# A change to a kernel

A Trainium2 kernel in raw Bass. Each change is traced through the code before it is run; then its result is given, and at the end why.

## The inputs

The reference program's inputs, by name, type and shape:

~~~text
x: float32 [32, 100, 128]
ctx_1024: float32 [32, 1444, 128]
mask_BxS2_bf1: bool [32, 1444]
g_xattn: float32 [2]
g_ffn: float32 [2]
L0_xattn_Wq1: float32 [128, 128]
L0_xattn_Wk1: float32 [128, 128]
L0_xattn_Wv1: float32 [128, 128]
L0_xattn_Wq2: float32 [128, 128]
L0_xattn_Wk2: float32 [128, 128]
L0_xattn_Wv2: float32 [128, 128]
L0_xattn_fc1_w: float32 [128, 128]
L0_xattn_fc1_b: float32 [128]
L0_xattn_fc2_w: float32 [128, 128]
L0_xattn_fc2_b: float32 [128]
L0_xattn_ln1_g: float32 [128]
L0_xattn_ln1_b: float32 [128]
L0_xattn_ln2_g: float32 [128]
L0_xattn_ln2_b: float32 [128]
L0_xattn_ln3_g: float32 [128]
L0_xattn_ln3_b: float32 [128]
L0_ffn_w_gate: float32 [512, 128]
L0_ffn_w_up: float32 [512, 128]
L0_ffn_w_down: float32 [128, 512]
L1_xattn_Wq: float32 [128, 128]
L1_xattn_bq: float32 [128]
L1_xattn_Wk: float32 [128, 128]
L1_xattn_bk: float32 [128]
L1_xattn_Wv: float32 [128, 128]
L1_xattn_bv: float32 [128]
L1_xattn_Wo: float32 [128, 128]
L1_xattn_bo: float32 [128]
L1_ffn_Wq: float32 [128, 128]
L1_ffn_bq: float32 [128]
L1_ffn_Wk: float32 [128, 128]
L1_ffn_bk: float32 [128]
L1_ffn_Wv: float32 [128, 128]
L1_ffn_bv: float32 [128]
L1_ffn_Wo: float32 [128, 128]
L1_ffn_bo: float32 [128]
L1_ffn_gW: float32 [128, 8]
L1_ffn_gb: float32 [8]
L1_ffn_W1: float32 [8, 128, 256]
L1_ffn_b1: float32 [8, 256]
L1_ffn_W2: float32 [8, 256, 128]
L1_ffn_b2: float32 [8, 128]
L1_ffn_ln1_g: float32 [128]
L1_ffn_ln1_b: float32 [128]
L1_ffn_ln2_g: float32 [128]
L1_ffn_ln2_b: float32 [128]
~~~

## The kernel

This version passes the check below. Parts that the changes do not touch are left out, as marked.

~~~python
from contextlib import ExitStack
import concourse.bass as bass
from concourse import mybir
F32 = mybir.dt.float32
F32R = mybir.dt.float32r
BF16 = mybir.dt.bfloat16
U8 = mybir.dt.uint8
U32 = mybir.dt.uint32
ALU = mybir.AluOpType
ACT = mybir.ActivationFunctionType
AX = mybir.AxisListType
D = 128
T = 100
S = 1444
BATCH = 32
GROUP = 4
GROUPS = BATCH // GROUP
TG = GROUP * T
HEADS, HD = 16, 8
HG = 4
HQ = HEADS * T
KT = -(-S // D)
REST = S - (KT - 1) * D
CHUNK = 482
SPAD = 3 * CHUNK
# ... lines 26 to 28 left out
PAIRED = 2 * 2 * T
INNER = 512
EXPERTS, FF = 8, 256
FT = EXPERTS * FF // D
EPS = 1e-5
DK_SCALE = float(HD) ** -0.5
# ... lines 35 to 40 left out
PAIR = 2 * GROUP
PAIRS = BATCH // PAIR
A_NORMS, A_TURNS = 6, 5
C_NORMS, C_TURNS = 3, 3
A_LOADS = (3, 3, 2)
# ... lines 46 to 52 stand in the diff
WGATE = WSTACK + 4 * 96
WPACK = WGATE + EXPERTS
CNAMES = ["fc1", "xq", "xk", "xv0", "xv1", "fq", "fk", "fv"]
# ... lines 56 to 59 left out
RNAMES = ["ln1g", "ln1b", "ln2g", "ln2b", "ln3g", "ln3b", "fc2b", "xbo", "fbo", "fln1g", "fln1b", "fln2g", "fln2b"]
RROW = {n: i * D for i, n in enumerate(RNAMES)}
RGB = len(RNAMES) * D
# ... lines 63 to 76 stand in the diff
a_chain a_cleared a_out_ready a_rstd_ready a_tokT_ready a_tok_ready a_tok_turned a_var_ready aqT_psum
aqT_ready aq_ready att_free att_ready attx_psum b2_psum b_chain b_cleared big_loaded c_chain c_cleared
c_rstd_ready c_tokT_ready c_tok_ready c_tok_turned c_var_ready c_x_loaded c_x_used consts_loaded down_psum
# ... lines 80 to 83 left out
pT_psum pT_ready pen_ready0 pen_stored pt_ready pv_done q_ready qbd_ready qexp_ready quotient_ready rT_ready
r_psum rd_ready ring_drained ring_filled row_ready s1_psum s2_psum s2m_psum setup_chain sm1_ready st_psum
v1_psum v1_ready v_cleared wT_psum wT_ready w_ready wo_psum wsum_psum wsum_ready x1_stored x_loaded x_used
z1_psum z2T_psum z2T_ready z2_psum
""".split()
def build(nc, x, ctxn, ctxt, mask, wpack, cpack, rpack, kpack, w1, w2, b2, wgu, out):
    with ExitStack() as ctx:
        def sb(name, shape, dt=F32):
            return ctx.enter_context(nc.sbuf_tensor(name, shape, dt))
# ... lines 93 to 97 left out
        t.sem = {n: ctx.enter_context(nc.semaphore(n)) for n in SIGNALS}
# ... lines 99 to 102 left out
        t.psum = ctx.enter_context(nc.psum_tensor("psum", [D, 8, 512], F32))
# ... lines 104 to 106 left out
        att = dram("att_scratch", [D, BATCH * PAIRED])
        t.W = sb("W", [D, WPACK])
        t.C = sb("C", [D, CPACK])
        t.R = sb("R", [T, RPACK])
        t.K = sb("K", [D, KPACK])
        t.B2 = sb("B2", [EXPERTS, D])
        t.M12 = sb("M12", [D, 2 * D])
        t.wq_int = sb("wq_int", [D, 3 * INNER], BF16)
        t.wscale = sb("wscale", [D, 12])
# ... lines 116 to 120 left out
        t.ident = t.K[:, K_ID:K_ID + D]
        t.mask16 = t.K[:, K_M16:K_M16 + HEADS]
        t.mask4 = t.K[:, K_M4:K_M4 + HG]
# ... lines 124 to 129 left out
        def bank(b, rows=D, cols=512, at=0):
            return t.psum[0:rows, b, at:at + cols]
        def tok_bank(b):
            return t.psum[0:T, b, :].rearrange("p (j d) -> p j d", j=GROUP)
        def ts_(j, n=T):
            return slice(j * n, (j + 1) * n)
        def linker(dve, chain):
            state = {"n": 0, "base": 0}
            def link(ins, plain=False):
                state["n"] += 1
                ins.then_inc(chain, 1)
                dve.wait_ge(chain, state["base"] + state["n"])
                if plain:
                    nc.vector.memset(t.carrier[:, :], 0.0)
            return link, state
        t.w, t.col, t.row, t.bank, t.tok_bank, t.ts_, t.linker = w, col, row, bank, tok_bank, ts_, linker
# ... lines 146 to 149 left out
def setup(nc, t, mask, wpack, cpack, rpack, kpack, b2, wgu, pen_dram):
    with ExitStack() as ctx:
        sem, wscale = t.sem, t.wscale
# ... lines 153 to 182 left out
        def _(pe):
            mm = nc.tensor.matmul
            pe.wait_ge(sem["consts_loaded"], 112)
            for n, (a, b) in enumerate((("q1T", "k1T"), ("q2T", "k2T"))):
                mm(t.bank(n, D, D), t.w(a), t.w(b), start=True, stop=True).then_inc(sem["m_turn_psum"], 1)
            pe.wait_ge(sem["wsum_ready"], 1)
            pe.wait_ge(sem["ones_ready"], 1)
            mm(t.bank(2, D, 3), t.ones[:, :], wscale[:, 0:3], start=True, stop=True).then_inc(sem["wsum_psum"], 1)
        @block.vector
        def _(dve):
            v = nc.vector
            link, state = t.linker(dve, sem["setup_chain"])
            ts = v.tensor_scalar
            dve.wait_ge(sem["consts_loaded"], 112)
            wv = WRAW[:, :].rearrange("p (m c) -> p m c", m=3)
            v.tensor_reduce(wscale[:, 0:3], wv, AX.X, ALU.add, apply_absolute_value=True).then_inc(sem["wsum_ready"], 1)
# ... lines 199 to 201 left out
            ts(PENR[:, :], PEN[:, :], -1.0, any_key[:, :], ALU.add, ALU.mult).then_inc(sem["pen_ready0"], 1)
# ... lines 203 to 211 left out
def stage_a(nc, t, x, ctxn, ctxt, x1, h3t):
    with ExitStack() as ctx:
        def sb(name, shape, dt=F32):
            return ctx.enter_context(nc.sbuf_tensor("a_" + name, shape, dt))
        sem, psum, K, wscale, tanhs, ident = t.sem, t.psum, t.K, t.wscale, t.tanhs, t.ident
        w, col, row, bank, tok_bank = t.w, t.col, t.row, t.bank, t.tok_bank
# ... lines 218 to 225 left out
        RT = sb("RT", [D, 2, TG])
        AT = sb("AT", [D, 2, TG])
# ... lines 228 to 231 left out
        CN = sb("CN", [D, 3, KT, D])
        PJ = sb("PJ", [T, 2, SPAD])
        PTA = sb("PTA", [D, 2, KT, T])
        EG = sb("EG", [T, 2, INNER])
        AQ = sb("AQ", [T, 2, INNER])
        AQT = sb("AQT", [D, 2, TG], BF16)
# ... lines 238 to 250 left out
        def _(sp):
# ... lines 252 to 254 left out
            def load_ctx(i, m):
# ... lines 256 to 260 left out
                sp.dma_start(CN[0:REST, m % 3, KT - 1, :], src[(KT - 1) * D:S, :]).then_inc(t.a_cn_loaded[m % 3], 16)
            def pair(i, more):
                for m in range(3, PAIR):
                    sp.wait_ge(sem["z2T_psum"], i * PAIR + m - 2)
                    load_ctx(i, m)
                if more:
                    sp.wait_ge(sem["x_used"], 2 * i + 2)
                    load_x(i + 1)
                    sp.wait_ge(sem["z2T_psum"], (i + 1) * PAIR)
# ... lines 270 to 298 left out
        def _(act):
            with act.Fori(0, PAIRS) as i:
# ... lines 301 to 305 left out
                for h in range(2):
                    act.wait_ge(sem["r_psum"], 4 * i + h + 1)
                    nc.scalar.copy(RT[:, h, :], bank(4 * h + 1, D, TG)).then_inc(sem["rT_ready"], 1)
                for h in range(2):
                    act.wait_ge(sem["v1_psum"], 2 * i + h + 1)
                    nc.scalar.copy(VS[:, h, :, :], tok_bank(4 * h + 2)).then_inc(sem["v1_ready"], 1)
                for h in range(2):
                    act.wait_ge(sem["sm1_ready"], 2 * i + h + 1)
                    for j in range(GROUP):
                        e = nc.scalar.activation(E1[:, h, j, :], E1[:, h, j, :], ACT.Exp, scale=DK_SCALE,
                                                 bias=sm[:, h, 1, j:j + 1], accum_out=sm[:, h, 2, j:j + 1])
                    e.then_inc(sem["e1_ready"], 1)
                for h in range(2):
                    act.wait_ge(sem["e1T_psum"], 2 * i + h + 1)
                    nc.scalar.copy(E1T[:, h, :], bank(4 * h, T, TG)).then_inc(sem["e1T_ready"], 1)
                turned(1, HT)
                for h in range(2):
                    act.wait_ge(sem["r_psum"], 4 * i + 2 + h + 1)
                    nc.scalar.copy(RT[:, h, :], bank(4 * h + 1, D, TG)).then_inc(sem["rT_ready"], 1)
                def probabilities(m):
# ... lines 326 to 328 left out
                        act.wait_ge(sem["pT_psum"], (i * PAIR + m - 1) * 3)
                    nc.scalar.activation(PJ[:, m % 2, :].rearrange("p (c k) -> p c k", c=3),
                                         psum[0:T, 3 * (m % 2):3 * (m % 2) + 3, 0:CHUNK], ACT.Exp,
# ... lines 332 to 334 left out
                for m in range(PAIR):
                    n = i * PAIR + m
                    for r in range(3):
                        act.wait_ge(sem["pT_psum"], n * 3 + r + 1)
                        if r == 0 and m >= 2:
# ... lines 340 to 354 stand in the diff
                    nc.scalar.activation(RT[:, h, :], bank(4 * h + 2, D, TG), ACT.Relu, bias=col("fc1")).then_inc(sem["f1_ready"], 1)
                for h in range(2):
                    act.wait_ge(sem["a_tok_turned"], (i * A_TURNS + 3) * 2 + h + 1)
                    nc.scalar.activation(HQT[:, h, :], bank(4 * h, D, TG), ACT.Copy, bias=-ROUND).then_inc(sem["a_tokT_ready"], 1)
                def gate(m):
                    h, j = divmod(m, GROUP)
                    n = i * PAIR + m
                    act.wait_ge(sem["gu_psum"], n + 1)
# ... lines 363 to 369 stand in the diff
                    if m + 1 < PAIR:
                        gate(m + 1)
                    act.wait_ge(sem["aqT_psum"], i * PAIR + m + 1)
# ... lines 373 to 376 left out
                for h in range(2):
                    act.wait_ge(sem["a_tok_turned"], (i * A_TURNS + 4) * 2 + h + 1)
                    act.wait_ge(sem["h3t_stored"], 32 * i + 1)
                    nc.scalar.copy(HOUT[:, h, :], bank(4 * h + 1, D, TG)).then_inc(sem["a_tokT_ready"], 1)
        @block.tensor
        def _(pe):
            mm = nc.tensor.matmul
            with pe.Fori(0, PAIRS) as i:
# ... lines 385 to 392 left out
                def per_seq(b, lhsT, rhs, sig):
                    for j in range(GROUP):
                        m = mm(bank(b, T, D, j * D), lhsT[:, t.ts_(j)], rhs, start=True, stop=True)
                    m.then_inc(sem[sig], 1)
                turn(0, H)
                for h in range(2):
                    wait_turned(0, h)
                    mm(bank(4 * h + 1, D, TG), t.M12[:, 0:D], HT[:, h, :], start=True, stop=True).then_inc(sem["r_psum"], 1)
                    per_seq(4 * h + 2, HT[:, h, :], w("v1"), "v1_psum")
                for h in range(2):
                    pe.wait_ge(sem["rT_ready"], 4 * i + h + 1)
                    for j in range(GROUP):
                        m = mm(bank(4 * h + 3, T, T, j * T), RT[:, h, t.ts_(j)], HT[:, h, t.ts_(j)], start=True, stop=True)
                    m.then_inc(sem["s1_psum"], 1)
                for h in range(2):
                    pe.wait_ge(sem["len1_ready"], 2 * i + h + 1)
                    mm(bank(4 * h + 1, T, GROUP), t.ones[0:1, 0:T], len1[:, h, :], start=True, stop=True).then_inc(sem["len1_psum"], 1)
# ... lines 410 to 414 left out
                for h in range(2):
                    pe.wait_ge(sem["e1T_ready"], 2 * i + h + 1)
                    pe.wait_ge(sem["v1_ready"], 2 * i + h + 1)
                    for j in range(GROUP):
                        m = mm(bank(4 * h + 2, T, D, j * D), E1T[:, h, t.ts_(j)], VS[:, h, j, :], start=True, stop=True)
                    m.then_inc(sem["z1_psum"], 1)
                turn(1, Y)
                for h in range(2):
                    wait_turned(1, h)
                    mm(bank(4 * h + 1, D, TG), t.M12[:, D:2 * D], HT[:, h, :], start=True, stop=True).then_inc(sem["r_psum"], 1)
                def scores(m):
# ... lines 426 to 431 left out
                    for c in range(3):
                        x_ = mm(bank(3 * (m % 2) + c, T, CHUNK), RT[:, h, t.ts_(j)],
                                CT[:, m % 3, c * CHUNK:(c + 1) * CHUNK], start=True, stop=True)
                    x_.then_inc(sem["s2_psum"], 1)
                def cut(m):
                    pe.wait_ge(sem["row_ready"], i * PAIR + m + 1)
                    for c in range(3):
                        x_ = mm(bank(3 * (m % 2) + c, T, CHUNK), t.cut_row[:, 0:T],
                                prow[:, m % 2, c * CHUNK:(c + 1) * CHUNK], start=False, stop=True, skip_group_check=True)
                    x_.then_inc(sem["s2m_psum"], 1)
                scores(0)
                cut(0)
                for m in range(PAIR):
                    n = i * PAIR + m
                    if m + 1 < PAIR:
# ... lines 447 to 472 stand in the diff
                    wait_turned(2, h)
                    mm(bank(4 * h + 2, D, TG), w("fc1"), HT[:, h, :], start=True, stop=True).then_inc(sem["f1_psum"], 1)
# ... lines 475 to 478 left out
                def gate_up(m):
# ... lines 480 to 482 left out
                    b = GU[m % 2]
                    mm(bank(b, T), HQT[:, h, t.ts_(j)], t.wq_int[:, 0:INNER], start=True, stop=True)
                    mm(bank(b + 1, T), HQT[:, h, t.ts_(j)], t.wq_int[:, INNER:2 * INNER], start=True, stop=True)\
# ... lines 486 to 489 left out
                for m in range(PAIR):
# ... lines 491 to 496 left out
                    for c in range(4):
                        x_ = nc.tensor.transpose(bank(3 + m % 2, D, T, c * T), AQ[:, m % 2, c * D:(c + 1) * D], ident[0:T, 0:T])
                    x_.then_inc(sem["aqT_psum"], 1)
# ... lines 500 to 502 left out
                    for c in range(4):
                        x_ = mm(bank(DOWN[m // GROUP], T, D, (m % GROUP) * D), AQT[:, m % 2, t.ts_(c)],
                                t.wq_int[:, 2 * INNER + c * D:2 * INNER + (c + 1) * D], start=(c == 0), stop=(c == 3))
                    x_.then_inc(sem["down_psum"], 1)
# ... lines 507 to 510 left out
        def _(dve):
            v = nc.vector
            link, state = t.linker(dve, sem["a_chain"])
            ts = v.tensor_scalar
# ... lines 515 to 519 left out
            with dve.Fori(0, PAIRS) as i:
# ... lines 521 to 525 left out
                def moments(h, src):
# ... lines 527 to 532 left out
                    ts(ve[:, h, :], mv[:, h, :, 1], EPS, None, ALU.add).then_inc(sem["a_var_ready"], 1)
# ... lines 534 to 559 left out
                for h in range(2):
# ... lines 561 to 563 left out
                    v.tensor_reduce(len1[:, h, :], E1[0:1, h, :, :], AX.X, ALU.add).then_inc(sem["len1_ready"], 1)
                for h in range(2):
                    s1 = psum[0:T, 4 * h + 3, 0:TG].rearrange("p (j k) -> p j k", j=GROUP)
                    s = sm[:, h, :, :]
                    E = E1[:, h, :, :]
# ... lines 569 to 575 left out
                    ts(s[:, 1, :], s[:, 0, :], -DK_SCALE, None, ALU.mult).then_inc(sem["sm1_ready"], 1)
# ... lines 577 to 579 left out
                for h in range(2):
                    dve.wait_ge(sem["z1_psum"], 2 * i + h + 1)
                    for j in range(GROUP):
                        last = v.scalar_tensor_tensor(out=U[:, h, j, :], in0=tok_bank(4 * h + 2)[:, j, :],
                                                      scalar=sm[:, h, 2, j:j + 1], in1=H[:, h, j, :],
                                                      op0=ALU.mult, op1=ALU.add)
# ... lines 586 to 589 left out
                for m in range(PAIR):
# ... lines 591 to 594 left out
                    link(ts(nz[:, :].rearrange("p (c k) -> p c k", c=3), sc[0:1, :, :], 0.0, None, ALU.not_equal, ALU.add,
                            accum_out=len2[:, :]))
                    link(ts(nz[:, :], key_row[:, :], len2[:, :], -0.5, ALU.add, ALU.add))
                    if m >= 2:
                        dve.wait_ge(sem["s2m_psum"], n - 1)
                    ts(prow[:, m % 2, :], nz[:, :], 0.0, None, ALU.min).then_inc(sem["row_ready"], 1)
# ... lines 601 to 603 left out
                    ts(sm[:, h, 4, j:j + 1], sm[:, h, 6, j:j + 1], -DK_SCALE, None, ALU.mult).then_inc(sem["max2_ready"], 1)
                for h in range(2):
                    dve.wait_ge(sem["e2_ready"], i * PAIR + (h + 1) * GROUP)
                    link(v.reciprocal(sm[:, h, 5, :], sm[:, h, 5, :]))
                for h in range(2):
                    dve.wait_ge(sem["z2_psum"], 2 * i + h + 1)
                    for j in range(GROUP):
                        last = v.scalar_tensor_tensor(out=U[:, h, j, :], in0=tok_bank(4 * h)[:, j, :],
                                                      scalar=sm[:, h, 5, j:j + 1], in1=Y[:, h, j, :],
                                                      op0=ALU.mult, op1=ALU.add)
# ... lines 614 to 617 left out
                for h in range(2):
                    dve.wait_ge(sem["f2_psum"], 2 * i + h + 1)
                    link(v.tensor_tensor(U[:, h, :, :], tok_bank(4 * h + 3), row("fc2b"), ALU.add))
                    link(v.tensor_tensor(U[:, h, :, :], U[:, h, :, :], Y[:, h, :, :], ALU.add))
                    moments(h, U)
                dve.wait_ge(sem["x1_stored"], 32 * i + 1)
                for h in range(2):
                    link(normed(3, h, U, Y, "ln3"))
                    v.scalar_tensor_tensor(out=X[:, h, :, :], in0=Y[:, h, :, :], scalar=tanhs[:, 0:1], in1=XIN[:, h, :, :],
                                           op0=ALU.mult, op1=ALU.add).then_inc(sem["x_used"], 1)
                    dve.wait_ge(sem["x_used"], 2 * i + h + 1)
                    moments(h, X)
                for h in range(2):
# ... lines 631 to 639 stand in the diff
                for m in range(PAIR):
                    h, j = divmod(m, GROUP)
                    n = i * PAIR + m
                    s = sm[:, h, :, :]
# ... lines 644 to 654 stand in the diff
                        dve.wait_ge(sem["aqT_psum"], n - 1)
                    quantise(E, AQ[:, m % 2, :], s[:, 13, j:j + 1], s[:, 14, j:j + 1]).then_inc(sem["aq_ready"], 1)
                    link(ts(s[:, 15, j:j + 1], s[:, 13, j:j + 1], s[:, 12, 0:1], None, ALU.mult))
                for h in range(2):
                    dve.wait_ge(sem["down_psum"], i * PAIR + (h + 1) * GROUP)
                    for j in range(GROUP):
                        last = v.scalar_tensor_tensor(out=X[:, h, j, :], in0=tok_bank(DOWN[h])[:, j, :],
                                                      scalar=sm[:, h, 15, j:j + 1], in1=X[:, h, j, :],
                                                      op0=ALU.mult, op1=ALU.add)
# ... lines 664 to 668 left out
                assert state["n"] == A_LINKS, state["n"]
# ... lines 670 to 682 left out
def ring_place(jobs, i):
    early = sum(kind in ("score", "value", "turn", "result") for _, _, kind, _ in jobs)
    if i < early:
        return i * TURN_AT // early
    return TURN_AT + (i - early) * (PLACES - TURN_AT) // (len(jobs) - early)
# ... lines 688 to 690 left out
def stage_b(nc, t, ctxt, mask, pen_dram, h3t, att):
    with ExitStack() as ctx:
        def sb(name, shape, dt=F32):
            return ctx.enter_context(nc.sbuf_tensor("b_" + name, shape, dt))
        sem, psum, K, W, xbq = t.sem, t.psum, t.K, t.W, t.xbq
        w, col, bank, ts_ = t.w, t.col, t.bank, t.ts_
# ... lines 697 to 706 left out
        KL = sb("KL", [D, S], F32R)
        KS = sb("KS", [D, 2, HG, PADK], F32R)
        QBD = sb("QBD", [D, QCH * D], F32R)
# ... lines 710 to 716 stand in the diff
        NMH = sb("NMH", [QCH, D], F32R)
        NML = sb("NML", [QCH, D], F32R)
        def wait(engine, semaphore, value):
# ... lines 720 to 727 left out
        def _(sp):
# ... lines 729 to 734 left out
            def stack_keys(g, j):
# ... lines 736 to 740 left out
                sp.dma_start(KS[98:99, j % 2, :, 0:S].bitcast(F32),
                             pen_dram[bass.ds(n, 1), :].unsqueeze(1).to_broadcast([1, HG, S]))\
# ... lines 743 to 747 left out
            def store(g, j):
                sp.dma_start(att[:, bass.ds((g * GROUP + j) * PAIRED, PAIRED)], AO[:, j % GROUP, :]).then_inc(t.att_stored[j % GROUP], 16)
# ... lines 750 to 785 left out
        def _(pool):
            pl = nc.gpsimd
            pl.memset(QBD[:, HQ:].bitcast(F32), 0.0)
            pl.memset(mx[:, :], 0.0).then_inc(sem["b_cleared"], 1)
            def spread(g, j):
# ... lines 791 to 793 left out
                pl.tensor_tensor(QBD[:, 0:HQ].rearrange("p (h q) -> p h q", h=HEADS),
                                 QT[:, ts_(j % GROUP)].unsqueeze(1).to_broadcast([D, HEADS, T]),
                                 t.mask16.unsqueeze(2).to_broadcast([D, HEADS, T]), ALU.mult).then_inc(sem["qbd_ready"], 1)
                wait(pool, sem["pv_done"], (n - 1) * KT)
                for hg in range(HG):
                    last = pl.tensor_tensor(QS[0:96, j % 2, hg * TG:(hg + 1) * TG].rearrange("p (h q) -> p h q", h=HG),
                                            QR[:, hg, ts_(j % GROUP)].bitcast(F32).unsqueeze(1).to_broadcast([96, HG, T]),
                                            K[0:96, K_M4:K_M4 + HG].unsqueeze(2).to_broadcast([96, HG, T]), ALU.mult)
                last.then_inc(sem["qexp_ready"], 1)
            def divide(g, j):
                n = g * GROUP + j
# ... lines 805 to 811 stand in the diff
                pl.tensor_tensor(both, both, bias, ALU.add).then_inc(sem["att_ready"], 1)
            spread(0, 0)
            pl.memset(V[:, :, 0:KT - 1, :, 16:32], 1.0)
            pl.memset(V[:, :, KT - 1, :, :], 0.0).then_inc(sem["v_cleared"], 1)
            pool.wait_ge(sem["v_cleared"], 1)
            pl.memset(V[0:REST, :, KT - 1, :, 16:32], 1.0).then_inc(sem["v_cleared"], 1)
# ... lines 818 to 830 left out
        def _(act):
            def slots(g, first, last):
                for j in range(GROUP):
                    n = g * GROUP + j
                    for kt in range(KT):
                        for a in range(2):
# ... lines 837 to 839 left out
                            nc.scalar.activation(PT[:, kt % 2, 2 * a:2 * a + 2, :], psum[:, 2 * a:2 * a + 2, 0:TG],
                                                 ACT.Exp).then_inc(sem["pt_ready"], 1)
# ... lines 842 to 846 left out
        def _(pe):
            mm = nc.tensor.matmul
            pe.wait_ge(sem["b_cleared"], 1)
            def job(at, r, g, j, kind, i):
# ... lines 851 to 853 left out
                if kind == "query":
                    if i == 0:
                        pe.wait_ge(sem["ht_loaded"], (g + (j // GROUP + 1)) * 16)
                    if i < 3:
                        c, size = Q_PARTS[i]
                        m = mm(bank(b, D, size), w("xqT"), HT[:, c:c + size], start=True, stop=True)
                    else:
                        c = WSTACK + 96 * (i - 3)
                        m = mm(bank(b, 96, TG), W[:, c:c + 96], HT[:, :], start=True, stop=True)
                elif kind == "key":
                    if i == 0:
                        pe.wait_ge(t.ct_loaded[j % 2], (2 * g + (j // 2 + 1)) * 16)
                    c, size = CHUNKS[i]
# ... lines 867 to 873 stand in the diff
                        m = mm(bank(b, rows, D, (k % 4) * D), CT[:, j % 2, k * D:k * D + rows], w("xvT"),
                               start=True, stop=True)
                elif kind == "score":
# ... lines 877 to 881 left out
                    m = mm(bank(b, D, size), QBD[:, q * D:(q + 1) * D], KH[:, c:c + size], start=True, stop=True)
# ... lines 883 to 886 left out
            def score_half(g, j, kt, a):
# ... lines 888 to 893 left out
                for hg in (2 * a, 2 * a + 1):
                    m = mm(bank(hg, D, TG), KS[0:STACK, j % 2, hg, kt * D:(kt + 1) * D],
                           QS[0:STACK, j % 2, hg * TG:(hg + 1) * TG], start=True, stop=True)
                m.then_inc(sem["st_psum"], 1)
            def weigh(g, j, kt, b):
# ... lines 899 to 902 left out
                for r in range(4):
                    m = mm(psum[32 * r:32 * r + 32, 6, b * 2 * T:(b + 1) * 2 * T], V[:, j % 2, kt, 4 * b + r, :],
# ... lines 905 to 940 left out
        def _(dve):
            v = nc.vector
            link, state = t.linker(dve, sem["b_chain"])
            ts = v.tensor_scalar
            v.memset(OD[:, :], 1.0)
# ... lines 946 to 948 left out
            def drain(at, r, g, j, kind, i):
# ... lines 950 to 952 left out
                drained = sem["ring_drained"]
                dve.wait_ge(sem["ring_filled"], at + 1)
                if kind == "query" and i < 3:
# ... lines 956 to 958 left out
                    ts(QT[:, c:c + size], bank(b, D, size), DK_SCALE, xbq[:, 0:1], ALU.mult, ALU.add)\
                        .then_inc(drained, 1)
                elif kind == "query":
                    hg = i - 3
                    ts(QF[:, :], bank(b, 96, TG), DK_SCALE, xbq[0:96, 2 + hg:3 + hg], ALU.mult, ALU.add)\
                        .then_inc(drained, 1)
                    dve.wait_ge(drained, at + 1)
                    link(v.tensor_copy(QH[:, :], QF[:, :]))
                    m = v.scalar_tensor_tensor(out=QR[:, hg, :], in0=QH[:, :].bitcast(F32), scalar=K[0:96, K_NEG1:K_NEG1 + 1],
                                               in1=QF[:, :], op0=ALU.mult, op1=ALU.add)
# ... lines 969 to 973 left out
                elif kind == "key":
# ... lines 975 to 977 left out
                    v.scalar_tensor_tensor(out=KF[:, c:c + size], in0=bank(b, D, size), scalar=col("xk"),
                                           in1=MB[:, p, c:c + size], op0=ALU.add, op1=ALU.mult).then_inc(drained, 1)
                    if i == 2:
                        dve.wait_ge(drained, at + 1)
                        wait(dve, t.ks_loaded[1 - p], (2 * g + (j - 1) // 2 + 1) * 16 * KS_DMAS)
                        v.tensor_copy(KH[:, :], KF[:, 0:S]).then_inc(sem["kh_ready"], 1)
                        dve.wait_ge(sem["kh_ready"], n + 1)
                        v.tensor_tensor(KL[:, :], KF[:, 0:S], KH[:, :].bitcast(F32), ALU.subtract)\
# ... lines 986 to 992 stand in the diff
                    if i == 0 and isinstance(g, int) and g == 0 and j == 0:
                        dve.wait_ge(sem["v_cleared"], 2)
                    rows_ = V[:, p, :, :, :].rearrange("p k g c -> p (k g) c")
                    if i < 2:
                        v.tensor_copy(rows_[:, 32 * i:32 * i + 32, 0:16],
                                      bank(b).rearrange("p (g c) -> p g c", c=16)).then_inc(drained, 1)
                    else:
                        v.tensor_copy(rows_[:, 64:88, 0:16], bank(b, D, 3 * D).rearrange("p (g c) -> p g c", c=16))
                        v.tensor_copy(rows_[0:REST, 88:96, 0:16],
                                      bank(b, REST, D, 3 * D).rearrange("p (g c) -> p g c", c=16)).then_inc(drained, 1)
                elif kind == "score":
                    q, c = divmod(i, 3)
                    v.tensor_reduce(part_max[:, q, c:c + 1], bank(b, D, CHUNKS[c][1]), AX.X, ALU.max).then_inc(drained, 1)
                    if i == 3 * QCH - 1:
                        dve.wait_ge(drained, at + 1)
                        v.tensor_reduce(mx[:, 0:QCH], part_max[:, :, :], AX.X, ALU.max, negate=True).then_inc(sem["mx_ready"], 1)
                else:
# ... lines 1010 to 1014 left out
                    v.memset(t.carrier[:, :], 0.0).then_inc(drained, 1)
            def gather(n):
                dve.wait_ge(sem["pv_done"], n * KT)
                wait(dve, sem["att_ready"], n - 1)
                v.tensor_copy(OD[:, :], bank(6, D, PAIRED)).then_inc(sem["att_free"], 1)
# ... lines 1020 to 1032 left out
            assert state["n"] == B_LINKS, state["n"]
            with dve.Fori(1, GROUPS - 1) as g:
                state["n"] = 0
                state["base"] = g * B_LINKS + first_links
                slots(g, False, False)
            state["n"] = 0
            state["base"] = (GROUPS - 1) * B_LINKS + first_links
# ... lines 1040 to 1042 left out
def stage_c(nc, t, x1, att, w1, w2, out):
    with ExitStack() as ctx:
        def sb(name, shape, dt=F32):
            return ctx.enter_context(nc.sbuf_tensor("c_" + name, shape, dt))
        sem, psum, K, tanhs, ident = t.sem, t.psum, t.K, t.tanhs, t.ident
        w, col, row, bank, tok_bank = t.w, t.col, t.row, t.bank, t.tok_bank
# ... lines 1049 to 1057 left out
        FQ = sb("FQ", [D, 2, TG])
        FK = sb("FK", [D, 2, TG])
        KBD = sb("KBD", [D, 2, HQ])
        P = sb("P", [T, 2, HQ])
        PT = sb("PT", [T, 2, 4, TG])
        HE = sb("HE", [D, 2, 2, TG])
# ... lines 1064 to 1077 left out
        def _(sp):
            def load(i):
                sp.dma_start(AIN[:, :, :, :].rearrange("p h j c -> p (h j c)"),
                             att[:, bass.ds(i * PAIR * PAIRED, PAIR * PAIRED)]).then_inc(sem["c_x_loaded"], 16)
# ... lines 1082 to 1091 left out
            sp.dma_start(W1[:, :], w1).then_inc(sem["big_loaded"], 16)
            sp.dma_start(W2[:, :], w2).then_inc(sem["big_loaded"], 16)
# ... lines 1094 to 1098 left out
        def _(pool):
            nc.gpsimd.memset(half[:, :], -0.5)
            nc.gpsimd.memset(VS[:, :, :, :, HD:HD + 1], 1.0).then_inc(sem["c_cleared"], 1)
# ... lines 1102 to 1108 left out
        def _(act):
            with act.Fori(0, PAIRS) as i:
# ... lines 1111 to 1115 left out
                for h in range(2):
# ... lines 1117 to 1122 left out
                    nc.scalar.copy(VS[:, h, :, :, :].rearrange("p j a d -> p (j a) d")[:, :, 0:HD],
                                   bank(4 * h + 3, T).rearrange("p (a d) -> p a d", d=HD)).then_inc(sem["fv_ready"], 1)
                def probabilities(m):
                    act.wait_ge(sem["fsub_ready"], i * PAIR + m + 1)
                    nc.scalar.activation(P[:, m % 2, :], P[:, m % 2, :], ACT.Exp).then_inc(sem["fe_ready"], 1)
                probabilities(0)
                for m in range(PAIR):
                    n = i * PAIR + m
                    for c in range(2):
# ... lines 1132 to 1135 left out
                        nc.scalar.copy(PT[:, m % 2, 2 * c:2 * c + 2, :], psum[0:T, b:b + 2, 0:TG]).then_inc(sem["feT_ready"], 1)
# ... lines 1137 to 1153 left out
                for h in range(2):
                    act.wait_ge(sem["gsub_ready"], 2 * i + h + 1)
                    nc.scalar.activation(gt[:, h, 1, :], gt[:, h, 1, :], ACT.Exp).then_inc(sem["gexp_ready"], 1)
                for h in range(2):
                    act.wait_ge(sem["wT_psum"], 2 * i + h + 1)
                    nc.scalar.copy(WT[:, h, :], bank(4 * h + 3, EXPERTS, TG)).then_inc(sem["wT_ready"], 1)
                for u in range(2, 2 * EXPERTS):
                    relu(u)
# ... lines 1162 to 1168 stand in the diff
                        pe.wait_ge(sem["c_tok_ready"], (i * C_TURNS + k) * 2 + h + 1)
                        for j in range(GROUP):
                            m = nc.tensor.transpose(bank(4 * h, D, T, j * T), src[:, h, j, :], ident[0:T, 0:T])
# ... lines 1172 to 1174 left out
                def per_seq(b, lhsT, rhs, sig, width=D):
                    for j in range(GROUP):
                        m = mm(bank(b, T, width, j * width), lhsT[:, t.ts_(j)], rhs, start=True, stop=True)
# ... lines 1178 to 1180 left out
                for h in range(2):
                    for j in range(GROUP):
                        for c in range(4):
                            m = mm(bank(4 * h, T, D, j * D), AIN[:, h, j, t.ts_(c)], w(f"xo{c}"), start=(c == 0), stop=(c == 3))
                    m.then_inc(sem["attx_psum"], 1)
                turn(0, H)
                for h in range(2):
                    wait_turned(0, h)
                    mm(bank(4 * h + 1, D, TG), w("fq"), HT[:, h, :], start=True, stop=True)
                    mm(bank(4 * h + 2, D, TG), w("fk"), HT[:, h, :], start=True, stop=True).then_inc(sem["fqk_psum"], 1)
                    per_seq(4 * h + 3, HT[:, h, :], w("fv"), "fv_psum")
                def scores(m):
# ... lines 1193 to 1199 left out
                    for c in range(4):
                        x_ = mm(bank(4 * (m % 2) + c, T, TG), FQ[:, h, t.ts_(j)], KBD[:, m % 2, c * TG:(c + 1) * TG],
                                start=True, stop=True)
                    x_.then_inc(sem["fs_psum"], 1)
                scores(0)
                scores(1)
                for m in range(PAIR):
# ... lines 1207 to 1209 left out
                    for a in range(HEADS):
                        x_ = nc.tensor.transpose(bank(4 * (m % 2) + a // 4, T, T, (a % 4) * T),
                                                 P[:, m % 2, a * T:(a + 1) * T], ident[0:T, 0:T])
                        if a % 8 == 7:
                            x_.then_inc(sem["feT_psum"], 1)
                    for a in range(HEADS):
                        if a % 8 == 0:
                            pe.wait_ge(sem["feT_ready"], 2 * n + a // 8 + 1)
                        x_ = mm(bank(4 * (m % 2), T, HD + 1, a * (HD + 1)), PT[:, m % 2, a // 4, t.ts_(a % 4)],
                                VS[:, h, j, a, :], start=True, stop=True)
                    x_.then_inc(sem["fo_psum"], 1)
# ... lines 1221 to 1230 left out
                def hidden(u):
                    h, e = divmod(u, EXPERTS)
                    for f in range(2):
                        n = 2 * e + f
                        if u >= 2:
# ... lines 1236 to 1241 stand in the diff
                    pe.wait_ge(sem["w_ready"], 2 * i + h + 1)
                    for j in range(GROUP):
                        x_ = nc.tensor.transpose(bank(4 * h + 3, EXPERTS, T, j * T),
                                                 gt[:, h, 2, j * EXPERTS:(j + 1) * EXPERTS], ident[0:T, 0:T])
                    x_.then_inc(sem["wT_psum"], 1)
# ... lines 1247 to 1249 left out
                for u in range(2 * EXPERTS):
# ... lines 1251 to 1254 left out
                    for j in range(GROUP):
                        for f in range(2):
                            n = 2 * e + f
                            x_ = mm(bank(3 + 4 * (u % 2), T, D, j * D), HE[:, u % 2, f, t.ts_(j)], W2[:, n * D:(n + 1) * D],
                                    start=(f == 0), stop=(f == 1))
                    x_.then_inc(sem["moe_y_psum"], 1)
# ... lines 1261 to 1263 left out
        def _(dve):
            v = nc.vector
            link, state = t.linker(dve, sem["c_chain"])
            ts = v.tensor_scalar
# ... lines 1268 to 1272 left out
            with dve.Fori(0, PAIRS) as i:
                state["n"] = 0
                state["base"] = i * C_LINKS
# ... lines 1276 to 1278 left out
                def moments(h, src):
# ... lines 1280 to 1285 left out
                    ts(ve[:, h, :], mv[:, h, :, 1], EPS, None, ALU.add).then_inc(sem["c_var_ready"], 1)
                def normed(k, h, src, dst, gain=None):
                    dve.wait_ge(sem["c_rstd_ready"], (i * C_NORMS + k) * 2 + h + 1)
                    for j in range(GROUP):
                        last = ts(dst[:, h, j, :], src[:, h, j, :], mv[:, h, j, 0:1], rs[:, h, j:j + 1],
# ... lines 1291 to 1297 left out
                for h in range(2):
                    dve.wait_ge(sem["attx_psum"], 2 * i + h + 1)
                    link(v.tensor_tensor(U[:, h, :, :], tok_bank(4 * h), row("xbo"), ALU.add))
                    v.scalar_tensor_tensor(out=X[:, h, :, :], in0=U[:, h, :, :], scalar=tanhs[:, 1:2], in1=XIN[:, h, :, :],
                                           op0=ALU.mult, op1=ALU.add).then_inc(sem["c_x_used"], 1)
# ... lines 1303 to 1306 left out
                def spread(m):
# ... lines 1308 to 1310 left out
                    v.tensor_tensor(KBD[:, m % 2, :].rearrange("p (h k) -> p h k", h=HEADS),
                                    FK[:, h, t.ts_(j)].unsqueeze(1).to_broadcast([D, HEADS, T]),
                                    t.mask16.unsqueeze(2).to_broadcast([D, HEADS, T]), ALU.mult).then_inc(sem["kbd_ready"], 1)
# ... lines 1314 to 1364 left out
                for h in range(2):
# ... lines 1366 to 1382 left out
                    v.tensor_tensor(gt[:, h, 2, :], gt[:, h, 2, :], gt[:, h, 5, :], ALU.add).then_inc(sem["w_ready"], 1)
# ... lines 1384 to 1387 left out
                def finish(h):
# ... lines 1389 to 1391 left out
                    v.scalar_tensor_tensor(out=OUT[:, h, :, :], in0=H[:, h, :, :], scalar=tanhs[:, 3:4], in1=X[:, h, :, :],
                                           op0=ALU.mult, op1=ALU.add).then_inc(sem["out_ready"], 1)
# ... lines 1394 to 1409 left out
                assert state["n"] == C_LINKS, state["n"]
def kernel(**inputs):
# ... lines 1412 to 1422 left out
    wo = a["L1_xattn_Wo"].T.reshape(2, 4, 2, HD, D)
    paired_bv = a["L1_xattn_bv"].reshape(2, 4, 2, HD)
    bv = np.zeros((2, 4, 4, HD), f)
    bv[:, :, 0:2] = paired_bv
    for b in range(2):
        for c in range(2):
            rows_ = np.zeros((4, 4, HD, D), f)
# ... lines 1430 to 1438 left out
    rows = {"ln1g": a["L0_xattn_ln1_g"], "ln1b": a["L0_xattn_ln1_b"], "ln2g": a["L0_xattn_ln2_g"], "ln2b": a["L0_xattn_ln2_b"],
# ... lines 1440 to 1442 left out
    rpack = np.concatenate([rows[n] for n in RNAMES] + [a["L1_ffn_gb"], a["g_xattn"], a["g_ffn"]])
    kpack = np.zeros((D, KPACK), f)
    p = np.arange(D)
    kpack[:, K_ID:K_ID + D] = np.eye(D)
    kpack[:, K_M16:K_M16 + HEADS] = p[:, None] // HD == np.arange(HEADS)[None]
    kpack[:, K_M4:K_M4 + HG] = p[:, None] // HD % HG == np.arange(HG)[None]
# ... lines 1449 to 1455 stand in the diff
        "mask": a["mask_BxS2_bf1"].view(np.uint8), "wpack": wpack, "cpack": cpack, "rpack": rpack, "kpack": kpack,
        "w1": a["L1_ffn_W1"].transpose(1, 0, 2).reshape(D, FT * D),
        "w2": a["L1_ffn_W2"].reshape(FT, D, D).transpose(1, 0, 2).reshape(D, FT * D),
# ... lines 1459 to 1472 left out
~~~

## The check

Each version is built for the chip and then run in the instruction-level simulator with its race detector on. The run must end, and the outputs must be finite and agree with the reference within bounds. A version can fail by a data race, a semaphore race, a deadlock, NaN or inf, wrong values, a read of memory that it has not written, or a refusal by the build. The simulator fills memory that was never written with NaN and refuses most reads of bytes that still belong to an earlier tile.

## Change 1, to the kernel above

~~~diff
--- before.py
+++ after.py
@@ -46,7 +46,7 @@
 GU = (1, 5)
 DOWN = (7, 0)
 HB = (0, 1, 4, 5)
-A_LINKS, B_LINKS, C_LINKS = 174, 11, 64
+A_LINKS, B_LINKS, C_LINKS = 158, 11, 64
 WNAMES = ["q1T", "k1T", "q2T", "k2T", "v1", "v2", "fc1", "fc2", "xqT", "xkT", "xvT", "xo0", "xo1", "xo2", "xo3", "fq", "fk", "fv", "fo"]
 WCOL = {n: i * D for i, n in enumerate(WNAMES)}
 WSTACK = len(WNAMES) * D
@@ -63,14 +63,14 @@
 RTANH = RGB + EXPERTS
 RPACK = RTANH + 4
 K_ID, K_M16, K_M4, K_NEG1, K_BASE, K_IOTA, K_SEL = 0, 128, 144, 148, 149, 249, 257
-KPACK = K_SEL + D
+KPACK = K_SEL + 2 * D
 SLOT_JOBS = JOBS + 1
 RING = (4, 5, 7)
 Q_PARTS = ((0, 136), (136, 132), (268, 132))
 Q_JOBS = 3 + HG
 PRO_JOBS = Q_JOBS + JOBS + 3
 PLACES = 4 * KT
-TURN_AT = 41
+TURN_AT = 43
 class Shared:
     pass
 SIGNALS = """
@@ -340,15 +340,14 @@
                             act.wait_ge(sem["z2T_psum"], n - 1)
                         if r < 2:
                             nc.scalar.copy(PTA[:, m % 2, 4 * r:4 * r + 4, :],
-                                           bank(6, D, TG).rearrange("p (k t) -> p k t", k=4)).then_inc(sem["pT_ready"], 1)
+                                           bank(6 + r, D, TG).rearrange("p (k t) -> p k t", k=4)).then_inc(sem["pT_ready"], 1)
                         else:
                             nc.scalar.copy(PTA[:, m % 2, 8:11, :], bank(6, D, 3 * T).rearrange("p (k t) -> p k t", k=3))
                             nc.scalar.copy(PTA[0:REST, m % 2, 11, :], bank(6, REST, T, 3 * T)).then_inc(sem["pT_ready"], 1)
                     if m + 1 < PAIR:
                         probabilities(m + 1)
-                    if m % GROUP == GROUP - 1:
-                        act.wait_ge(sem["z2T_psum"], n + 1)
-                        nc.scalar.copy(AT[:, m // GROUP, :], bank(7, D, TG)).then_inc(sem["z2T_ready"], 1)
+                    act.wait_ge(sem["z2T_psum"], n + 1)
+                    nc.scalar.copy(AT[:, m // GROUP, t.ts_(m % GROUP)], bank(7, D, T, TG)).then_inc(sem["z2T_ready"], 1)
                 turned(2, HT)
                 for h in range(2):
                     act.wait_ge(sem["f1_psum"], 2 * i + h + 1)
@@ -363,7 +362,7 @@
                     act.wait_ge(sem["factors_ready"], 2 * i + h + 1)
                     if m >= 2:
                         act.wait_ge(sem["aq_ready"], n - 1)
-                    nc.scalar.activation(EG[:, m % 2, :], bank(GU[m % 2], T, INNER), ACT.Exp,
+                    nc.scalar.activation(EG[:, m % 2, :], bank(GU[m % 2], T, INNER), ACT.Tanh,
                                          scale=sm[:, h, 9, j:j + 1]).then_inc(sem["eg_ready"], 1)
                 gate(0)
                 for m in range(PAIR):
@@ -447,26 +446,26 @@
                         scores(m + 1)
                     pe.wait_ge(sem["e2_ready"], n + 1)
                     for r in range(3):
-                        if r:
-                            pe.wait_ge(sem["pT_ready"], n * 3 + r)
+                        if r == 2:
+                            pe.wait_ge(sem["pT_ready"], n * 3 + 1)
                         for k in range(4 * r, 4 * r + 4):
                             rows = D if k < KT - 1 else REST
-                            x_ = nc.tensor.transpose(bank(6, rows, T, (k % 4) * T), PJ[:, m % 2, k * D:k * D + rows],
+                            x_ = nc.tensor.transpose(bank(6 + r % 2, rows, T, (k % 4) * T), PJ[:, m % 2, k * D:k * D + rows],
                                                      ident[0:T, 0:T])
                         x_.then_inc(sem["pT_psum"], 1)
                     if m + 1 < PAIR:
                         cut(m + 1)
                     pe.wait_ge(t.a_cn_loaded[m % 3], (A_LOADS[m % 3] * i + m // 3 + 1) * 32)
                     pe.wait_ge(sem["pT_ready"], n * 3 + 3)
-                    if m == GROUP:
-                        pe.wait_ge(sem["z2T_ready"], 2 * i + 1)
+                    if m:
+                        pe.wait_ge(sem["z2T_ready"], n)
                     for k in range(KT):
                         rows = D if k < KT - 1 else REST
-                        x_ = mm(bank(7, D, T, (m % GROUP) * T), CN[0:rows, m % 3, k, :], PTA[0:rows, m % 2, k, :],
+                        x_ = mm(bank(7, D, T, TG), CN[0:rows, m % 3, k, :], PTA[0:rows, m % 2, k, :],
                                 start=(k == 0), stop=(k == KT - 1))
                     x_.then_inc(sem["z2T_psum"], 1)
                 for h in range(2):
-                    pe.wait_ge(sem["z2T_ready"], 2 * i + h + 1)
+                    pe.wait_ge(sem["z2T_ready"], i * PAIR + (h + 1) * GROUP)
                     per_seq(4 * h, AT[:, h, :], w("v2"), "z2_psum")
                 turn(2, Y)
                 for h in range(2):
@@ -631,9 +630,9 @@
                     s = sm[:, h, :, :]
                     link(normed(4, h, X, H))
                     tok_done(quantise(H[:, h, :, :], U[:, h, :, :], s[:, 7, :], s[:, 8, :]), 3, h)
-                    ts(s[:, 9, :], s[:, 7, :], wscale[0:T, 3:4], -1.0 / 127.0, ALU.mult, ALU.mult)
-                    ts(s[:, 10, :], s[:, 7, :], wscale[0:T, 3:4], 1.0 / 127.0, ALU.mult, ALU.mult)
+                    ts(s[:, 9, :], s[:, 7, :], wscale[0:T, 3:4], 0.5 / 127.0, ALU.mult, ALU.mult)
                     link(ts(s[:, 11, :], s[:, 7, :], wscale[0:T, 4:5], 1.0 / 127.0, ALU.mult, ALU.mult))
+                    v.tensor_tensor(s[:, 10, :], s[:, 9, :], s[:, 11, :], ALU.mult)
                     link(ts(s[:, 12, 0:1], wscale[0:T, 5:6], tanhs[:, 2:3], None, ALU.mult))
                     ts(s[:, 12, 0:1], s[:, 12, 0:1], 1.0 / 127.0, None, ALU.mult).then_inc(sem["factors_ready"], 1)
                     dve.wait_ge(sem["factors_ready"], 2 * i + h + 1)
@@ -644,11 +643,8 @@
                     b = GU[m % 2]
                     E = EG[:, m % 2, :]
                     dve.wait_ge(sem["eg_ready"], n + 1)
-                    link(ts(E, E, 1.0, None, ALU.add))
-                    link(v.reciprocal(E, E))
-                    link(v.scalar_tensor_tensor(out=E, in0=bank(b, T), scalar=s[:, 10, j:j + 1], in1=E,
-                                                op0=ALU.mult, op1=ALU.mult))
-                    v.scalar_tensor_tensor(out=E, in0=bank(b + 1, T), scalar=s[:, 11, j:j + 1], in1=E,
+                    link(v.scalar_tensor_tensor(out=E, in0=E, scalar=1.0, in1=bank(b, T), op0=ALU.add, op1=ALU.mult))
+                    v.scalar_tensor_tensor(out=E, in0=bank(b + 1, T), scalar=s[:, 10, j:j + 1], in1=E,
                                            op0=ALU.mult, op1=ALU.mult).then_inc(sem["gu_used"], 1)
                     dve.wait_ge(sem["gu_used"], n + 1)
                     if m >= 2:
@@ -710,7 +706,7 @@
         QS = sb("QS", [D, 2, QCH * D], F32R)
         PT = sb("PT", [D, 2, HG, TG])
         OD = sb("OD", [D, PAIRED])
-        RD = sb("RD", [D, PAIRED])
+        RD = sb("RD", [D, PAIRED // 2])
         AO = sb("AO", [D, GROUP, PAIRED])
         part_max = sb("part_max", [D, QCH, 3])
         mx = sb("mx", [D, 16])
@@ -805,7 +801,10 @@
                 q = (j - 1) % GROUP
                 pool.wait_ge(sem["rd_ready"], n + 1)
                 wait(pool, t.att_stored[q], (g + (j - 1) // GROUP) * 16)
-                pl.tensor_tensor(AO[:, q, :], OD[:, :], RD[:, :], ALU.mult).then_inc(sem["quotient_ready"], 1)
+                pl.tensor_tensor(AO[:, q, :].rearrange("p (b c t) -> p b c t", b=2, c=2),
+                                 OD[:, :].rearrange("p (b c t) -> p b c t", b=2, c=2),
+                                 RD[:, :].rearrange("p (b t) -> p b t", b=2).unsqueeze(2).to_broadcast([D, 2, 2, T]),
+                                 ALU.mult).then_inc(sem["quotient_ready"], 1)
                 pool.wait_ge(sem["quotient_ready"], n)
                 both = AO[:, q, :].rearrange("p (b c) -> p b c", b=2)
                 bias = t.C[:, CCOL["xv0"]:CCOL["xv0"] + 2].unsqueeze(2).to_broadcast([D, 2, 2 * T])
@@ -867,7 +866,10 @@
                     m = mm(bank(b, D, size), w("xkT"), CT[:, j % 2, c:c + size], start=True, stop=True)
                 elif kind == "result":
                     wait(pe, sem["att_free"], n - 1)
-                    m = mm(bank(b, D, PAIRED), K[:, K_SEL:K_SEL + D], OD[:, :], start=True, stop=True)
+                    pairs = OD[:, :].rearrange("p (b c t) -> p b c t", b=2, c=2)
+                    for c in range(2):
+                        m = mm(bank(b, D, PAIRED // 2).rearrange("p (b t) -> p b t", b=2),
+                               K[:, K_SEL + c * D:K_SEL + (c + 1) * D], pairs[:, :, c, :], start=(c == 0), stop=(c == 1))
                 elif kind == "value":
                     for k in range(4 * i, 4 * i + 4):
                         rows = D if k < KT - 1 else REST
@@ -986,7 +988,7 @@
                             .then_inc(sem["kl_ready"], 1)
                 elif kind == "result":
                     wait(dve, sem["att_ready"], n - 2)
-                    v.reciprocal(RD[:, :], bank(b, D, PAIRED)).then_inc(drained, 1)
+                    v.reciprocal(RD[:, :], bank(b, D, PAIRED // 2)).then_inc(drained, 1)
                     dve.wait_ge(drained, at + 1)
                     v.memset(t.carrier[:, :], 0.0).then_inc(sem["rd_ready"], 1)
                 elif kind == "value":
@@ -1162,7 +1164,6 @@
         @block.tensor
         def _(pe):
             mm = nc.tensor.matmul
-            pe.wait_ge(sem["big_loaded"], 32)
             with pe.Fori(0, PAIRS) as i:
                 def turn(k, src):
                     for h in range(2):
@@ -1236,6 +1237,7 @@
                             pe.wait_ge(sem["moe_h_ready"], (i * 2 * EXPERTS + u) * 2 + f - 3)
                         mm(bank(HB[(2 * u + f) % 4], D, TG), W1[:, n * D:(n + 1) * D], HT[:, h, :],
                            start=True, stop=True).then_inc(sem["moe_h_psum"], 1)
+                pe.wait_ge(sem["big_loaded"], 32)
                 hidden(0)
                 hidden(1)
                 for h in range(2):
@@ -1449,7 +1451,9 @@
     kpack[32:64, K_NEG1] = -1.0
     t = np.arange(T)
     kpack[:T, K_BASE:K_BASE + T] = np.where(t[None] <= t[:, None], -(t[None] + 0.5), -1e6)
-    kpack[:, K_SEL:K_SEL + D] = (p[:, None] % 32 == 16) & (p[:, None] // 32 == p[None] // 32)
+    for c in range(2):
+        here = (p // HD % 4 == 1) if c else (p // HD % 4 != 1)
+        kpack[:, K_SEL + c * D:K_SEL + (c + 1) * D] = (p[:, None] % 32 == 16) & (p[:, None] // 32 == p[None] // 32) & here[None]
     kpack[:, K_IOTA:K_IOTA + EXPERTS] = np.arange(EXPERTS)
     arrays = {
         "x": a["x"].transpose(1, 0, 2), "ctxn": a["ctx_1024"], "ctxt": a["ctx_1024"].transpose(0, 2, 1),
~~~

### Trace

1. Inventory.
- `A_LINKS` 174 to 158.
- `KPACK` grows by 128 columns; `TURN_AT` 41 to 43.
- ACT stage A: copy r=1 reads bank 7. `AT` is copied per sequence from bank 7 columns 400 to 499, with `z2T_ready` raised per m.
- ACT gate: Exp becomes Tanh.
- PE stage A: transposes go to `bank(6 + r % 2)`. The `pT_ready` wait exists only for r=2. z2T goes to bank 7 column 400, with new `z2T_ready` waits.
- DVE: factors `s[:,9..11]` and gate arithmetic on `E`.
- Stage b: `RD` halved, the pool divide uses a broadcast, and the result job is two matmuls over `K_SEL`.
- Stage c: the `big_loaded` wait moves into the loop.
- Host: `kpack` selection columns.

2. Link count. Before, each m had links on the add, the reciprocal and the first product. Now it has one on the first product, so 2 fewer per m over 8 m gives 16. The factor block has two links on s11 and s12 before and after. 174 - 16 = 158, which agrees.

3. Gate arithmetic. s9 = 0.5·s7·w3/127, so Tanh yields tanh(g/2). E becomes (tanh + 1)·bank(b), and the second product multiplies by bank(b+1) and s10 = s9·s11. That is g·0.5·(1+tanh(g/2))·u, which is silu(g)·u. Each product takes one PSUM input, which VectorE allows. Is s10 complete before use? s9 is issued ahead of s11, whose link waits; s10 precedes the linked s12, and `factors_ready` follows. It holds. E is linked between its two products, and `gu_used` follows both bank reads.

4. Result job. `OD` viewed as (b=2, c=2, t=100), slice c, is 2x100 columns; output is 200 columns in one bank. c=0 has start=True and c=1 accumulates. The stationary for c=0 fills output partitions outside 8..15 of each 32, and c=1 fills 8..15; the other outputs of each matmul are zeros, so the sum is a positive denominator everywhere. Rows 0..7 want c=0 and rows 8..15 want c=1. The mismatched halves are finite and, by the printed zero-filled `rows_`, meant to meet zero weights; its fill is left out. `RD` 200 wide matches `.rearrange("p (b t) ...", b=2)` broadcast to [D,2,2,T]. K is loaded whole with the new `KPACK`.

5. `TURN_AT`. Early jobs spread over 43 of 48 places, later ones over 5. Order is unchanged by `ring_place`, since both formulas are monotone and stay below 48. The job list and slot loops are left out, so no cycle can be shown.

6. `big_loaded`. Waiting for 32 before `hidden(0)` on each trip is satisfied for good after both loads. Whether an earlier stage c matmul reads W1 or W2: the printed ones use W1 in `hidden` and W2 after it. Closed.

7. z2T counts. ACT raises `z2T_ready` once per m. PE at m waits for n = 8i+m, meaning the copy of m-1. For i=0, m=1 waits 1; m=4 waits 4; m=7 waits 7. `per_seq` waits 4 and then 8; at i=1 it waits 12 and 16. ACT waits `z2T_psum` n+1, reached after the m matmuls. No cycle. Column 400+100 = 500 fits 512.

8. Accumulation bits in bank 7. Transposes of r=1 with their clearing flag come before the z2T group on PE, and no other write falls inside the 12 matmuls. The group's own start clears again. Sums are sound.

9. pT slots. r=0 in bank 6 for m: PE passed `pT_ready` 3n at the end of the previous trip, so bank 6 is free. r=1 in bank 7: the previous r=1 copy is under the same count. r=2 in bank 6 waits 3n+1, the r=0 copy. The z2T matmuls wait 3n+3, so they cannot meet the ACT read of bank 7 columns 0..399.

10. Can r=1 of m meet the ACT read of bank 7 columns 400..499 from m-1? ACT in trip m-1 does the pT copies, then `probabilities(m)`, which precedes the copy, and only then `act.wait_ge(sem["z2T_psum"], n + 1)` and the `AT` copy. PE in trip m runs `scores(m + 1)`, `pe.wait_ge(sem["e2_ready"], n + 1)`, transposes r=0 into bank 6, then r=1 into bank 7. The e2 signal of m belongs to `probabilities(m)`, issued before the `AT` copy, so it does not cover that copy. The `z2T_ready` wait stands after all the transposes.

11. Numbers, i=0, m=7: PE ends the z2T of m=6 with `z2T_psum` = 7. There is no `scores(8)`. `e2_ready` 8 may already stand, since `probabilities(7)` ran in ACT trip 6 before the copy. PE goes straight to four transposes in bank 6 and four in bank 7. ACT starts the `AT` copy for m=6 on the same `z2T_psum` 7 and reads bank 7 on partitions 0..127. r=1 writes partitions 0..127 of bank 7. At m=1 the pair is separated only by the duration of `scores(2)`, with no semaphore from the copy.

12. Could an omitted line order them? After the `AT` copy of m-1, ACT's next work in trip m is the pT copies, which themselves wait for the transposes of m. Only `z2T_ready` follows the copy before that, and it used to count twice per pair, so an unchanged wait inside `scores` would not match it. The old code used bank 7 for z2T alone and waited at `m == GROUP` before writing it again after the read.

13. Does disjoint columns save it? The Trainium skill's PSUM page states that a TensorE write and a ScalarE read of one bank and quadrant at once raise `PSUM_COLLISION`, at disjoint columns too, and that guarding must go by bank × quadrant. So columns 0..399 against 400..499 is still a conflict.

14. Weighing. Counts, gate algebra, denominators and the moved wait hold. The uncovered pair is r=1 transposes against the previous `AT` copy in bank 7, present in every trip from m=1 and tightest at m=7. The forecast is a PSUM bank conflict reported as a data race, with slight doubt whether the detector flags disjoint columns.

Verdict before the run: it fails with a data race (chance of passing: 12 in 100).

### Result

The version failed with a data race.

~~~text
PsumBankConflict: PSUM bank conflict (core 0): Activation READ(psum) and the earlier PE WRITE(psum) both use PSUM bank 7, partitions 0-31, and nothing orders them: the earlier instruction is PE instruction #104 and engine Activation is only synchronized with PE instructions through #93.
Prior Instruction I-974 :  PE Matmult out=[dt.float32@psum_set+3884:[[4096, 128], [1, 100]]] in=[dt.float32@K_set:[[513, 100], [1, 100]], dt.float32@a_PJ_set+2342:[[2892, 100], [1, 128]]] start_tensor_calc=True stop_tensor_calc=True is_transpose=True tile_size=(128, 128) tile_position=(0, 0)  update:S[pT_psum]++1
Current Instruction I-526 : ACT TensorCopy wait:S[z2T_psum]>=R[Activation_tmp_502] out=[dt.float32@a_AT_set:[[800, 128], [1, 100]]] in=[dt.float32@psum_set+3984:[[4096, 128], [1, 100]]]  update:S[z2T_ready]++1
~~~

## Trying a fix

Step 10 found it. PE #104 writes `psum_set+3884`, bank 7 column 300, from `a_PJ_set+2342`: k=7 of m=1. Activation I-526 reads `psum_set+3984`, column 400, for m=0. The `z2T_ready` wait must precede the r=1 transposes, the first bank 7 write of each sequence.

~~~diff
--- before.py
+++ after.py
@@ -447,4 +447,6 @@
                     pe.wait_ge(sem["e2_ready"], n + 1)
                     for r in range(3):
+                        if r == 1 and m:
+                            pe.wait_ge(sem["z2T_ready"], n)
                         if r == 2:
                             pe.wait_ge(sem["pT_ready"], n * 3 + 1)
@@ -458,6 +460,4 @@
                     pe.wait_ge(t.a_cn_loaded[m % 3], (A_LOADS[m % 3] * i + m // 3 + 1) * 32)
                     pe.wait_ge(sem["pT_ready"], n * 3 + 3)
-                    if m:
-                        pe.wait_ge(sem["z2T_ready"], n)
                     for k in range(KT):
                         rows = D if k < KT - 1 else REST
~~~

Count n is raised by the `AT` copy of m-1, which needs only the finished z2T sum of m-1, so the earlier wait closes no cycle. It covers the r=1 transposes and, by queue order, the z2T matmuls behind them. At m=0 the previous pair's wait for all eight copies serves. The remaining risk is a second fault hidden behind this stop in stage b or c, likely small: `TURN_AT` or the split result job. Chance of passing: 87 in 100.

The patched version passed the check.

The run confirms the moved wait and, with it, `TURN_AT` 43 and the split result job under this check; the patched version was not run on a chip. The patch cures the fault and gives up only the overlap of the r=1 transposes with the previous `AT` copy. The forecast's "needs only the finished z2T sum of m-1" is false: in ACT's queue the pT copies of m-1 and then `probabilities(m)` come first, both in trip m-1. No cycle closes all the same, because PE has already passed the `e2_ready` count that `probabilities(m)` raises.

## Why change 1 failed

The deciding rule, from the Trainium skill's PSUM page and the message, is that order goes by bank and quadrant even for disjoint columns.

Before the change the transposes used bank 6 only. Within the per-sequence loop bank 7 held z2T alone, and the wait at `m == GROUP` guarded its reuse after the `AT` copy.

On a chip, overlap of the two raises `PSUM_COLLISION` and can corrupt the read. Whether they overlap is timing, not run.

The trace in hindsight. Step 10 decided it, and step 13 supplied the bank rule.

Step 12 has one false aside: "The old code used bank 7 for z2T alone". The s1 products use `bank(4 * h + 3, ...)`, bank 7 at h=1, and `DOWN = (7, 0)` uses it too. It was alone only inside the per-sequence loop. Step 11 also says that at m=1 the pair is separated only by the duration of `scores(2)`; the four bank 6 transposes stand between as well, and they order nothing either.

The recounts of 158 links, waits 1, 4, 7, 8, 12, 16 and column 500 hold. The message settles the doubts on disjoint columns (step 14) and on a hidden wait in `scores` (step 12). Steps 4, 5 and 6 leaned on left-out lines. The patched version keeps what they examined, `TURN_AT` 43 included, and passed.

To carry over. When a change puts a second kind of write into a PSUM bank that another engine drains, check that each such write is ordered after the drain before it, by the drain's own signal or by one that follows it, and judge the overlap by bank and quadrant, not by columns.
